# A change to a kernel

A Trainium2 kernel in Tile for eight cores. Each change is traced through the code before it is run; then its result is given, and at the end why.

## The inputs

From the reference program:

~~~python
kernel_name = 'mk_adj_resnorm_d4_adj_256_d4dc5c'
~~~

The reference program's inputs, by name, type and shape, before any split over the cores:

~~~text
x: bfloat16 [4096, 256]
adj: bfloat16 [4096, 4096]
L0_gnn_Wqkv: bfloat16 [256, 768]
L0_gnn_bqkv: bfloat16 [768]
L0_gnn_Wout: bfloat16 [256, 256]
L0_gnn_bout: bfloat16 [256]
L0_gnn_graph_bias: bfloat16 [1, 1, 1]
L1_gnn_W: bfloat16 [256, 256]
L1_gnn_a: bfloat16 [512]
L2_gnn_W: bfloat16 [256, 256]
L2_gnn_b: bfloat16 [256]
L3_gnn_W: bfloat16 [256, 256]
~~~

## The kernel

This version passes the check below.

~~~python
from concourse import bass, mybir, masks
BF = mybir.dt.bfloat16
F32 = mybir.dt.float32
I32 = mybir.dt.int32
ALU = mybir.AluOpType
ACTF = mybir.ActivationFunctionType
AX = mybir.AxisListType
EPS = 1e-5
D_LO, D_HI = 1e-25, 1e30
AB_HI = 30.0
T = 4
R = 8
KV = 516
GROUP = [list(range(R))]
def input_shard_spec():
    return {"adj": (("core_a", "core_b", "hbm"), None)}
def kernel(tc, ins, outs):
    nc = tc.nc
    pid = nc.sync.partition_id()
    pidv = nc.vector.partition_id()
    out = outs[0]
    with tc.sbuf_pool(name="keep", bufs=1) as keep, tc.sbuf_pool(name="work", bufs=2) as work:
        ET = mybir.EngineType
        early = tc.manual_schedule(engines={ET.PE, ET.Activation, ET.DVE, ET.Pool, ET.SP})
        early.__enter__()
        nc.scalar.preload_act_table_set("natural_log_exp_and_others")
        xo = keep.tile([128, T, 256], BF, name="xo")
        nc.sync.dma_start(out=xo[:], in_=ins["x"][bass.ds(pid * 512, 512), :].rearrange("(t p) d -> p t d", p=128))
        wqkv = keep.tile([128, 2, 768], BF, name="wqkv")
        bqk = keep.tile([128, 4], BF, name="bqk")
        bvr = keep.tile([1, 256], BF, name="bvr")
        gb = keep.tile([128, 1], BF, name="gb")
        ident = keep.tile([128, 128], BF, name="ident")
        qblk = keep.tile([128, 2, T, 2, 128], BF, name="qblk")
        a12 = keep.tile([128, 2, 2], BF, name="a12")
        a12s = keep.tile([128, 4], BF, name="a12s")
        bias0 = keep.tile([128, 256], BF, name="bias0")
        bias2 = keep.tile([128, 256], BF, name="bias2")
        wout = keep.tile([128, 2, 256], BF, name="wout")
        w1 = keep.tile([128, 2, 260], BF, name="w1")
        w2n = keep.tile([128, 2, 256], BF, name="w2n")
        w3 = keep.tile([128, 2, 256], BF, name="w3")
        eps = keep.tile([128, 1], F32, name="eps")
        nc.vector.memset(eps[:], EPS)
        onesc = keep.tile([128, 1], BF, name="onesc")
        nc.vector.memset(onesc[:], 1.0)
        onesr = keep.tile([1, 128], BF, name="onesr")
        nc.vector.memset(onesr[:], 1.0)
        bqkf = keep.tile([128, 4], F32, name="bqkf")
        gbf = keep.tile([128, 1], F32, name="gbf")
        adjT = [keep.tile([128, R, 512], BF, name=f"adjT{t}") for t in range(T)]
        kvs_all = keep.tile([128, T, KV], BF, name="kvs")
        kvs = [kvs_all[:, t, :] for t in range(T)]
        kva = [keep.tile([128, R, KV], BF, name=f"kva{t}") for t in range(T)]
        s1 = [keep.tile([128, 259], BF, name=f"s1_{t}") for t in range(T)]
        e1 = [keep.tile([128, R, 260], BF, name=f"e1_{t}") for t in range(T)]
        s2 = [keep.tile([128, 258], BF, name=f"s2_{t}") for t in range(T)]
        s3 = [keep.tile([128, 256], BF, name=f"s3_{t}") for t in range(T)]
        s4 = [keep.tile([128, 256], BF, name=f"s4_{t}") for t in range(T)]
        cb = keep.tile([128, 512], F32, name="cb")
        eb = keep.tile([128, 512], BF, name="eb")
        xb = keep.tile([128, T, 256], F32, name="xb")
        xn = keep.tile([128, T, 256], BF, name="xn")
        x2p = keep.tile([128, T, 256], F32, name="x2p")
        deg = keep.tile([128, T], F32, name="deg")
        dinv = keep.tile([128, T], F32, name="dinv")
        dinv2 = keep.tile([128, T], F32, name="dinv2")
        av = keep.tile([128, T], F32, name="av")
        w2T = keep.tile([128, 2, 256], BF, name="w2T")
        wa1r = keep.tile([128, 2, 2, 128], BF, name="wa1r")
        bad = keep.tile([128, T], F32, name="bad")
        flag = keep.tile([1, 1], I32, name="flag")
        shared = [a[:] for g in (kva, e1) for a in g]
        adjq = ins["adj"].rearrange("(q p) c -> q p c", p=128)
        outv = out[:, :].rearrange("(r t p) f -> t p r f", r=R, p=128)
        def gather(dst, src, cc, k):
            dst = dst[:, :, 0:src.shape[-1]]
            inc = cc.remote_dma_broadcast_einops(dst, src[:], remote_sem=cc.sems[k], repeat="R p f -> S p R f")
            cc.wait_inc(cc.sems[k], inc, acquire=[dst])
        def rsqrt(o, i, bias):
            nc.scalar.activation(o, i, ACTF.Ln, bias=bias)
            nc.scalar.activation(o, o, ACTF.Exp, scale=-0.5)
        def ln_tiles():
            return work.tile([128, 6], F32, name="st"), work.tile([128, 2], F32, name="mv"), work.tile([128, 1], F32, name="rs")
        def layernorm(src_ap, dst):
            st, mv, rs = ln_tiles()
            nc.vector.bn_stats(out=st[:], in_=src_ap)
            nc.vector.bn_aggr(out=mv[:], in_=st[:])
            rsqrt(rs[:], mv[:, 1:2], eps[:])
            nc.vector.tensor_scalar(out=dst, in0=src_ap, scalar1=mv[:, 0:1], scalar2=rs[:], op0=ALU.subtract, op1=ALU.mult)
        def transposed_stages(psum, src_bf):
            tp = psum.tile([128, 2, 128], BF, name="xtp", tag="ep", bufs=1)
            for k in range(2):
                nc.tensor.transpose(tp[:, k, :], src_bf[:, k * 128:(k + 1) * 128], ident[:])
            yield
            xt = work.tile([128, 2, 128], BF, name="xt")
            nc.scalar.copy(xt[:], tp[:])
            return xt
        def transposed(psum, src_bf, tag="ep"):
            tp = psum.tile([128, 2, 128], BF, name="xtp", tag=tag, bufs=2 if tag == "tp" else 1)
            for k in range(2):
                nc.tensor.transpose(tp[:, k, :], src_bf[:, k * 128:(k + 1) * 128], ident[:])
            xt = work.tile([128, 2, 128], BF, name="xt")
            nc.scalar.copy(xt[:], tp[:])
            return xt
        def accumulators(psa):
            return [psa.tile([128, 512], F32, name="accs", tag=f"accs{q}", bufs=1) for q in range(T)]
        def l0_head(acc, t, slow):
            a4 = acc[:, 0:260].rearrange("p (h c) -> p h c", h=4)
            den = work.tile([128, 4], F32, name="den")
            nc.vector.tensor_copy(den[:], a4[:, :, 64])
            rc = work.tile([128, 4], F32, name="rc")
            nc.vector.reciprocal(rc[:], den[:])
            o = work.tile([128, 4, 64], BF, name="o")
            nc.vector.tensor_tensor(out=o[:], in0=a4[:, :, 0:64], in1=rc[:].unsqueeze(2).to_broadcast([128, 4, 64]), op=ALU.mult)
            if not slow:
                nc.vector.tensor_copy(deg[:, t:t + 1], acc[:, 260:261])
            return den, o
        def l0_epilogue(ps, den, o, t, slow, cc):
            ot = yield from transposed_stages(ps, o[:].rearrange("p h c -> p (h c)"))
            yield
            py = ps.tile([128, 256], F32, name="py", tag="ep", bufs=1)
            for k in range(2):
                nc.tensor.matmul(py[:], lhsT=ot[:, k, :], rhs=wout[:, k, :], start=(k == 0), stop=(k == 1))
            yield
            y = work.tile([128, 256], F32, name="y")
            nc.vector.tensor_tensor(out=y[:], in0=py[:], in1=xb[:, t, :], op=ALU.add)
            st, mv, rs = ln_tiles()
            nc.vector.bn_stats(out=st[:], in_=y[:])
            nc.vector.bn_aggr(out=mv[:], in_=st[:])
            yield
            yield
            rsqrt(rs[:], mv[:, 1:2], eps[:])
            yield
            nc.vector.tensor_scalar(out=xn[:, t, :], in0=y[:], scalar1=mv[:, 0:1], scalar2=rs[:], op0=ALU.subtract, op1=ALU.mult)
            yield
            x1T = yield from transposed_stages(ps, xn[:, t, :])
            yield
            pw = ps.tile([128, 258], F32, name="pw", tag="ep", bufs=1)
            for k in range(2):
                nc.tensor.matmul(pw[:], lhsT=x1T[:, k, :], rhs=w1[:, k, 0:258], start=(k == 0), stop=False, skip_group_check=True)
            for k in range(2):
                nc.tensor.matmul(pw[:, 256:258], lhsT=x1T[:, k, :], rhs=w1[:, k, 258:260], start=False, stop=(k == 1), skip_group_check=True)
            yield
            if slow:
                nc.vector.tensor_copy(av[:, t:t + 1], pw[:, 256:257])
                nc.vector.tensor_copy(s1[t][:, 0:256], pw[:, 0:256])
                nc.vector.memset(s1[t][:, 256:257], 1.0)
            else:
                B = work.tile([128, 1], F32, name="B")
                nc.scalar.activation(B[:], pw[:, 257:258], ACTF.Exp)
                nc.scalar.copy(s1[t][:, 256:257], B[:])
                nc.vector.tensor_scalar(out=s1[t][:, 0:256], in0=pw[:, 0:256], scalar1=B[:], scalar2=None, op0=ALU.mult)
            nc.vector.tensor_copy(s1[t][:, 257:258], pw[:, 257:258])
            nc.vector.tensor_tensor(out=s1[t][:, 258:259], in0=pw[:, 257:258], in1=s1[t][:, 257:258], op=ALU.subtract)
            gather(e1[t], s1[t], cc, 4 + t)
            if not slow:
                ok = work.tile([128, 6], F32, name="ok")
                nc.vector.tensor_copy(ok[:, 4:6], pw[:, 256:258])
                yield
                pb = ps.tile([128, 128], F32, name="pb", tag="ep", bufs=1)
                for k in range(2):
                    for x in range(2):
                        nc.tensor.matmul(pb[:], lhsT=wa1r[:, k, x, :], rhs=x1T[:, k, :], start=(k == 0 and x == 0), stop=(k == 1 and x == 1))
                yield
                c = slice(t * 128, (t + 1) * 128)
                nc.scalar.activation(eb[:, c], pb[:], ACTF.Exp, scale=-0.8)
                nc.vector.tensor_scalar(out=cb[:, c], in0=pb[:], scalar1=-0.8, scalar2=None, op0=ALU.mult)
                yield
                nc.gpsimd.tensor_tensor(out=ok[:, 4:6], in0=ok[:, 4:6], in1=ok[:, 4:6], op=ALU.mult)
                nc.gpsimd.tensor_scalar(out=ok[:, 4:6], in0=ok[:, 4:6], scalar1=AB_HI * AB_HI, scalar2=None, op0=ALU.is_lt)
                hi = work.tile([128, 4], F32, name="hi")
                nc.gpsimd.tensor_scalar(out=hi[:], in0=den[:], scalar1=D_HI, scalar2=None, op0=ALU.is_lt)
                nc.gpsimd.tensor_scalar(out=ok[:, 0:4], in0=den[:], scalar1=D_LO, scalar2=None, op0=ALU.is_gt)
                nc.gpsimd.tensor_tensor(out=ok[:, 0:4], in0=ok[:, 0:4], in1=hi[:], op=ALU.mult)
                nc.gpsimd.tensor_tensor(out=ok[:, 0:2], in0=ok[:, 0:2], in1=ok[:, 2:4], op=ALU.mult)
                nc.gpsimd.tensor_tensor(out=ok[:, 0:2], in0=ok[:, 0:2], in1=ok[:, 4:6], op=ALU.mult)
                nc.gpsimd.tensor_tensor(out=ok[:, 0:1], in0=ok[:, 0:1], in1=ok[:, 1:2], op=ALU.mult)
                nc.gpsimd.tensor_scalar(out=bad[:, t:t + 1], in0=ok[:, 0:1], scalar1=-1.0, scalar2=1.0, op0=ALU.mult, op1=ALU.add)
            yield
        def l1_epilogue(ps, acc, t, cc):
            rc = work.tile([128, 1], F32, name="rc1")
            nc.vector.reciprocal(rc[:], acc[:, 256:257])
            y = work.tile([128, 256], F32, name="y")
            nc.vector.scalar_tensor_tensor(out=y[:], in0=acc[:, 0:256], scalar=rc[:], in1=xn[:, t, :], op0=ALU.mult, op1=ALU.add)
            st, mv, rs = ln_tiles()
            nc.vector.bn_stats(out=st[:], in_=y[:])
            nc.vector.bn_aggr(out=mv[:], in_=st[:])
            yield
            rsqrt(rs[:], mv[:, 1:2], eps[:])
            yield
            nc.vector.tensor_scalar(out=xn[:, t, :], in0=y[:], scalar1=mv[:, 0:1], scalar2=rs[:], op0=ALU.subtract, op1=ALU.mult)
            yield
            x2T = transposed(ps, xn[:, t, :], "tp")
            yield
            pz = ps.tile([128, 256], F32, name="pz", tag=("acc", "ep")[t % 2], bufs=1)
            for k in range(2):
                nc.tensor.matmul(pz[:], lhsT=x2T[:, k, :], rhs=w2T[:, k, :], start=(k == 0), stop=(k == 1))
            yield
            nc.vector.tensor_scalar(out=s2[t][:, 0:256], in0=pz[:], scalar1=dinv2[:, t:t + 1], scalar2=None, op0=ALU.mult)
            nc.gpsimd.tensor_copy(s2[t][:, 256:258], bad[:, t:t + 1].to_broadcast([128, 2]))
            gather(kva[t], s2[t], cc, 8 + t)
            nc.gpsimd.tensor_tensor(out=x2p[:, t, :], in0=xn[:, t, :], in1=bias2[:], op=ALU.add)
            yield
        def l2_epilogue(ps, acc, t, cc):
            y = work.tile([128, 256], F32, name="y")
            nc.vector.scalar_tensor_tensor(out=y[:], in0=acc[:, 0:256], scalar=dinv2[:, t:t + 1], in1=x2p[:, t, :], op0=ALU.mult, op1=ALU.add)
            st, mv, rs = ln_tiles()
            nc.vector.bn_stats(out=st[:], in_=y[:])
            nc.vector.bn_aggr(out=mv[:], in_=st[:])
            rsqrt(rs[:], mv[:, 1:2], eps[:])
            nc.vector.tensor_scalar(out=xn[:, t, :], in0=y[:], scalar1=mv[:, 0:1], scalar2=rs[:], op0=ALU.subtract, op1=ALU.mult)
            yield
            yield
            yield
            yield
            x3T = transposed(ps, xn[:, t, :], "tp")
            yield
            yield
            pz = ps.tile([128, 256], F32, name="pz", tag=("acc", "ep")[t % 2], bufs=1)
            for k in range(2):
                nc.tensor.matmul(pz[:], lhsT=x3T[:, k, :], rhs=w3[:, k, :], start=(k == 0), stop=(k == 1))
            nc.vector.tensor_scalar(out=s3[t][:], in0=pz[:], scalar1=dinv[:, t:t + 1], scalar2=None, op0=ALU.mult)
            gather(e1[t], s3[t], cc, 12 + t)
            yield
        def l3_epilogue(ps, acc, t, cc):
            hr = work.tile([128, 256], F32, name="hr")
            nc.scalar.activation(hr[:], acc[:, 0:256], ACTF.Relu, scale=dinv[:, t:t + 1])
            y = work.tile([128, 256], F32, name="y")
            nc.vector.tensor_tensor(out=y[:], in0=hr[:], in1=xn[:, t, :], op=ALU.add)
            layernorm(y[:], s4[t][:])
            gather(kva[t], s4[t], cc, 16 + t)
            nc.sync.dma_start(out=outv[t], in_=kva[t][:, :, 0:256])
            yield
        def propagate(ps, psa, src, epilogue, cc, active, advance, middle=None):
            acc = accumulators(psa)
            def part(t, q, last=False):
                for r in range(R):
                    nc.tensor.matmul(acc[q][:, 0:256], lhsT=adjT[t][:, r, q * 128:(q + 1) * 128], rhs=src[t][:, r, 0:256], start=(t == 0 and r == 0), stop=(t == T - 1 and r == R - 1))
                    if r % 4 == 3:
                        advance()
            for t, q in ((0, 0), (0, 1), (1, 0), (1, 1), (0, 2), (0, 3)):
                part(t, q)
            if middle:
                middle()
            for q in range(T):
                if q >= 2:
                    part(1, q)
                for t in range(2, T):
                    part(t, q)
                active.append(epilogue(ps, acc[q], q, cc))
        def sum_flags(ps):
            pfl = ps.tile([1, R], F32, name="pfl", tag="ep", bufs=1)
            for t in range(T):
                nc.tensor.matmul(pfl[:], lhsT=onesc[:], rhs=kva[t][:, :, 256], start=(t == 0), stop=(t == T - 1))
            fl = work.tile([1, 1], F32, name="fl")
            nc.vector.tensor_reduce(out=fl[:], in_=pfl[:], op=ALU.add, axis=AX.X)
            nc.vector.tensor_copy(flag[:], fl[:])
        def tail_layers(ps, psa, cc, active, advance, middle=None):
            propagate(ps, psa, kva, l2_epilogue, cc, active, advance)
            propagate(ps, psa, e1, l3_epilogue, cc, active, advance, middle)
            while active:
                advance()
        def slow_path():
            with (tc.psum_pool(name="ps", bufs=2) as ps, tc.psum_pool(name="psa", bufs=1) as psa,
                  tc.sbuf_pool(name="slow", bufs=1) as sl,
                  tc.collective(replica_groups=GROUP, shared_outs=shared, sems=20) as cc):
                na = sl.tile([128, R, T, 128], BF, name="na")
                mk = sl.tile([128, R, T, 128], BF, name="mk")
                s = sl.tile([128, T, R, 128], F32, name="s")
                p = sl.tile([128, T, R, 128], BF, name="p")
                ones = sl.tile([128, 128], BF, name="ones")
                nc.vector.memset(ones[:], 1.0)
                def chunks():
                    for t in range(T):
                        for g in (0, 4):
                            yield t, g, s[:, t, g:g + 4, :], na[:, g:g + 4, t, :], mk[:, g:g + 4, t, :]
                def masked(sc, mc, big):
                    pen = sl.tile([128, 4, 128], F32, name="pen", bufs=2)
                    nc.vector.tensor_scalar(out=pen[:], in0=mc, scalar1=big, scalar2=-big, op0=ALU.mult, op1=ALU.add)
                    nc.vector.tensor_tensor(out=sc, in0=sc, in1=mc, op=ALU.mult)
                    nc.vector.tensor_tensor(out=sc, in0=sc, in1=pen[:], op=ALU.add)
                def softmax_sum(acc_ap, rhs):
                    m = sl.tile([128, 1], F32, name="m")
                    flat = s[:].rearrange("p t r c -> p (t r c)")
                    nc.vector.tensor_reduce(out=m[:], in_=flat, op=ALU.max, axis=AX.X)
                    nm = sl.tile([128, 1], F32, name="nm")
                    nc.vector.tensor_scalar(out=nm[:], in0=m[:], scalar1=-1.0, scalar2=None, op0=ALU.mult)
                    for t in range(T):
                        nc.scalar.activation(p[:, t], s[:, t], ACTF.Exp, bias=nm[:])
                    for t in range(T):
                        tp = ps.tile([128, R, 128], BF, name="ptp", tag="tp")
                        for r in range(R):
                            nc.tensor.transpose(tp[:, r, :], p[:, t, r, :], ident[:])
                        pT = sl.tile([128, R, 128], BF, name="pT", bufs=2)
                        nc.vector.tensor_copy(pT[:], tp[:])
                        for r in range(R):
                            nc.tensor.matmul(acc_ap, lhsT=pT[:, r, :], rhs=rhs(t, r), start=(t == 0 and r == 0), stop=(t == T - 1 and r == R - 1), skip_group_check=True)
                def drain(gen):
                    for _ in gen:
                        pass
                for t in range(T):
                    gather(kva[t], kvs[t], cc, t)
                for q in range(T):
                    nc.sync.dma_start(out=na[:].rearrange("p r t c -> p (r t c)"), in_=adjq[q])
                    nc.vector.tensor_scalar(out=mk[:], in0=na[:], scalar1=0.0, scalar2=None, op0=ALU.not_equal)
                    o4 = sl.tile([128, 260], F32, name="o4")
                    for hd in range(4):
                        pr, hh = hd // 2, hd % 2
                        for t, g, sc, nac, mc in chunks():
                            S = psa.tile([128, 4, 128], F32, name="Sq", tag="accs0")
                            for r in range(4):
                                nc.tensor.matmul(S[:, r, :], lhsT=qblk[:, pr, q, hh, :], rhs=kva[t][:, g + r, pr * 128:(pr + 1) * 128], start=True, stop=True, skip_group_check=True)
                            gba = sl.tile([128, 4, 128], F32, name="gba", bufs=2)
                            nc.vector.tensor_scalar(out=gba[:], in0=nac, scalar1=gbf[:], scalar2=None, op0=ALU.mult)
                            nc.vector.scalar_tensor_tensor(out=sc, in0=S[:], scalar=0.125, in1=gba[:], op0=ALU.mult, op1=ALU.add)
                            masked(sc, mc, 1e9)
                        acc = psa.tile([128, 512], F32, name="acch", tag="accs1")
                        softmax_sum(acc[:, 0:65], lambda t, r: kva[t][:, r, 256 + hd * 65:256 + (hd + 1) * 65])
                        nc.vector.tensor_copy(o4[:, hd * 65:(hd + 1) * 65], acc[:, 0:65])
                    den, o = l0_head(o4, q, True)
                    drain(l0_epilogue(ps, den, o, q, True, cc))
                bf = sl.tile([128, T, R, 2], F32, name="bf")
                for t in range(T):
                    nc.vector.tensor_copy(bf[:, t], e1[t][:, :, 257:259])
                for q in range(T):
                    nc.sync.dma_start(out=na[:].rearrange("p r t c -> p (r t c)"), in_=adjq[q])
                    nc.vector.tensor_scalar(out=mk[:], in0=na[:], scalar1=0.0, scalar2=None, op0=ALU.is_gt)
                    own = mk[:, bass.ds(pidv, 1), q, :]
                    nc.vector.tensor_tensor(out=own, in0=own, in1=ident[:].unsqueeze(1), op=ALU.max)
                    for t, g, sc, nac, mc in chunks():
                        S = psa.tile([128, 4, 128], F32, name="bq", tag="accs0")
                        for r in range(4):
                            for x in range(2):
                                dg = sl.tile([128, 128], BF, name="dg", bufs=2)
                                nc.vector.tensor_scalar(out=dg[:], in0=ident[:], scalar1=bf[:, t, g + r, x:x + 1], scalar2=None, op0=ALU.mult)
                                nc.tensor.matmul(S[:, r, :], lhsT=ones[:], rhs=dg[:], start=(x == 0), stop=(x == 1), skip_group_check=True)
                        z = sl.tile([128, 4, 128], F32, name="z", bufs=2)
                        nc.vector.tensor_scalar(out=z[:], in0=S[:], scalar1=av[:, q:q + 1], scalar2=None, op0=ALU.add)
                        nc.vector.scalar_tensor_tensor(out=sc, in0=z[:], scalar=0.2, in1=z[:], op0=ALU.mult, op1=ALU.max)
                        masked(sc, mc, 9e15)
                    acc = psa.tile([128, 512], F32, name="acch", tag="accs1")
                    softmax_sum(acc[:, 0:257], lambda t, r: e1[t][:, r, 0:257])
                    h1 = sl.tile([128, 257], F32, name="h1", tag=f"h1_{q}")
                    nc.vector.tensor_copy(h1[:], acc[:, 0:257])
                    drain(l1_epilogue(ps, h1, q, cc))
                active = []
                def advance():
                    for a in list(active):
                        drain(a)
                        active.remove(a)
                tail_layers(ps, psa, cc, active, advance)
        with tc.psum_pool(name="ps", bufs=2) as ps, tc.collective(replica_groups=GROUP, shared_outs=shared, sems=20) as cc:
            psa_open = tc.psum_pool(name="psa", bufs=1, reuse_waits="tile")
            with tc.sbuf_pool(name="m0p", bufs=1) as m0p:
                m0 = [m0p.tile([128, R, 512], BF, name=f"m0_{t}") for t in range(T)]
                fac = {}
                bbs = {}
                def factors_sum(t):
                    bbs[t] = work.tile([128, R], F32, name="bb", tag=f"bb{t}", bufs=1)
                    nc.vector.tensor_tensor(out=bbs[t][:], in0=e1[t][:, :, 257], in1=e1[t][:, :, 258], op=ALU.add)
                def factors(t):
                    if t not in bbs:
                        factors_sum(t)
                    bb = bbs[t]
                    Ff = work.tile([128, R], F32, name="Ff", tag=f"Ff{t}", bufs=1)
                    nc.scalar.activation(Ff[:], bb[:], ACTF.Exp, scale=-0.8)
                    lf = work.tile([128, R], F32, name="lf", tag=f"lf{t}", bufs=1)
                    nc.vector.tensor_scalar(out=lf[:], in0=bb[:], scalar1=-0.8, scalar2=None, op0=ALU.mult)
                    fac[t] = (Ff, lf)
                with tc.sbuf_pool(name="l0", bufs=1) as l0, tc.psum_pool(name="pss", bufs=2) as pss:
                    anat = [l0.tile([128, R, T, 128], BF, name="anat", tag="anat", bufs=2) for q in range(T)]
                    def load_adj(eng, q):
                        eng.dma_start(out=anat[q][:].rearrange("p r t c -> p (r t c)"), in_=adjq[q])
                    nc.scalar.dma_start(out=wqkv[:], in_=ins["L0_gnn_Wqkv"].rearrange("(k p) n -> p k n", p=128))
                    with nc.allow_non_contiguous_dma(reason="small vectors"):
                        nc.scalar.dma_start(out=bqk[:], in_=ins["L0_gnn_bqkv"][0:512].rearrange("(c p) -> p c", p=128))
                        nc.scalar.dma_start(out=bvr[:], in_=ins["L0_gnn_bqkv"][512:768].rearrange("(o n) -> o n", o=1))
                        nc.scalar.dma_start(out=gb[:], in_=ins["L0_gnn_graph_bias"].rearrange("a b c -> a (b c)").to_broadcast([128, 1]))
                    load_adj(nc.sync, 0)
                    nc.sync.dma_start(out=w1[:, :, 0:256], in_=ins["L1_gnn_W"].rearrange("(k p) n -> p k n", p=128))
                    nc.sync.dma_start(out=w2n[:], in_=ins["L2_gnn_W"].rearrange("(k p) n -> p k n", p=128))
                    with nc.allow_non_contiguous_dma(reason="small vector"):
                        nc.sync.dma_start(out=a12s[:], in_=ins["L1_gnn_a"].rearrange("(c p) -> p c", p=128))
                    masks.make_identity(nc, ident[:])
                    nc.vector.memset(qblk[:], 0.0)
                    nc.vector.memset(kvs_all[:, :, 256:516].rearrange("p t (h c) -> p t h c", h=4)[:, :, :, 64:65], 1.0)
                    wps = ps.tile([128, 512], F32, name="wps", tag="ep", bufs=1)
                    for _ in range(7):
                        nc.tensor.matmul(wps[:], lhsT=qblk[:, 0, 0, 0, :], rhs=qblk[:, 0, 0:2, :, :], start=True, stop=True)
                    xoT = l0.tile([128, 2, 512], BF, name="xoT")
                    for k in range(2):
                        tp = ps.tile([128, 512], BF, name="tp0", tag="tp")
                        for t in range(T):
                            nc.tensor.transpose(tp[:, t * 128:(t + 1) * 128], xo[:, t, k * 128:(k + 1) * 128], ident[:])
                        (nc.vector.tensor_copy if k == 0 else nc.scalar.copy)(xoT[:, k, :], tp[:])
                    nc.vector.tensor_copy(bqkf[:], bqk[:])
                    nc.vector.tensor_copy(gbf[:], gb[:])
                    steps = [(q, t) for q in range(T) for t in range(T)]
                    items = [(q, t, r) for (q, t) in steps for r in range(0, R, 2)]
                    tps, ees, nzs, mms, Ss, pes, pms, accs = {}, {}, {}, {}, {}, {}, {}, {}
                    PE_BIAS = (6,)
                    gbi = l0.tile([128, 2, 128], BF, name="gbi")
                    for i in range(2):
                        nc.vector.tensor_scalar(out=gbi[:, i, :], in0=ident[:], scalar1=gbf[:], scalar2=8.0, op0=ALU.mult, op1=ALU.mult)
                    def b_transpose(n):
                        if n < len(steps):
                            q, t = steps[n]
                            tps[n] = ps.tile([128, R, 128], BF, name="tpa", tag="tp")
                            for r in range(R):
                                nc.tensor.transpose(tps[n][:, r, :], anat[q][:, r, t, :], ident[:])
                    def b_copy(n):
                        if n < len(steps):
                            q, t = steps[n]
                            nc.vector.tensor_copy(adjT[t][:, :, q * 128:(q + 1) * 128], tps[n][:])
                    def b_exp(n):
                        if n < len(steps):
                            ees[n] = l0.tile([128, 6, 128], BF, name="ee", bufs=2)
                            nc.scalar.activation(ees[n][:, 0:6, :], tps[n][:, 0:6, :], ACTF.Exp, scale=gbf[:])
                    def b_nonzero(n):
                        if n < len(steps):
                            q, t = steps[n]
                            nzs[n] = l0.tile([128, R, 128], BF, name="nz", bufs=2)
                            nc.vector.tensor_scalar(out=nzs[n][:], in0=adjT[t][:, :, q * 128:(q + 1) * 128], scalar1=0.0, scalar2=None, op0=ALU.not_equal)
                    def b_mask(n):
                        if n < len(steps):
                            mms[n] = l0.tile([128, 6, 128], BF, name="mm", bufs=2)
                            nc.vector.tensor_tensor(out=mms[n][:, 0:6, :], in0=ees.pop(n)[:, 0:6, :], in1=nzs[n][:, 0:6, :], op=ALU.mult)
                    def b_mask1(n):
                        q, t = steps[n]
                        qc = slice(q * 128, (q + 1) * 128)
                        nc.gpsimd.tensor_scalar(out=m0[t][:, :, qc], in0=adjT[t][:, :, qc], scalar1=0.0, scalar2=None, op0=ALU.is_gt)
                    def own_mask1(n):
                        q, t = steps[n]
                        if t == q:
                            own = m0[t][:, bass.ds(pidv, 1), q * 128:(q + 1) * 128]
                            nc.vector.tensor_tensor(out=own, in0=own, in1=ident[:].unsqueeze(1), op=ALU.max)
                    def scores(n):
                        if n < len(items):
                            q, t, r = items[n]
                            Ss[n] = pss.tile([128, 4, 2, 128], F32, name="S", tag="S", bufs=2)
                            if r in PE_BIAS:
                                for i in range(2):
                                    for hh in range(2):
                                        nc.tensor.matmul(Ss[n][:, 2 * hh:2 * hh + 2, i, :], lhsT=anat[q][:, r + i, t, :], rhs=gbi[:], start=(i == 0), stop=False, skip_group_check=True)
                            for i in range(2):
                                for pr in range(2):
                                    for hh in range(2):
                                        pp = slice(hh * 64, hh * 64 + 64)
                                        nc.tensor.matmul(Ss[n][:, 2 * hh + pr, i, :], lhsT=kva[t][pp, r + i, pr * 128:(pr + 1) * 128], rhs=qblk[pp, pr, q, hh, :], start=(r not in PE_BIAS), stop=True, skip_group_check=True)
                    def expo(n):
                        pes[n] = l0.tile([128, 4, 2, 128], BF, name="pe", bufs=3)
                        nc.scalar.activation(pes[n][:], Ss.pop(n)[:], ACTF.Exp, scale=0.125)
                    def mask(n):
                        q, t, r = items[n]
                        pms[n] = l0.tile([128, 4, 2, 128], BF, name="pm", bufs=4)
                        nc.vector.tensor_tensor(out=pms[n][:], in0=pes.pop(n)[:], in1=(nzs if r in PE_BIAS else mms)[n // 4][:, r:r + 2, :].unsqueeze(1).to_broadcast([128, 4, 2, 128]), op=ALU.mult)
                    def values(n):
                        q, t, r = items[n]
                        if t == 0 and r == 0:
                            accs[q] = ps.tile([128, 261], F32, name="acc", tag="acc", bufs=1)
                        acc, pm = accs[q], pms.pop(n)
                        for i in range(2):
                            first, last = (t == 0 and r + i == 0), (t == T - 1 and r + i == R - 1)
                            for hd in range(4):
                                nc.tensor.matmul(acc[:, hd * 65:(hd + 1) * 65], lhsT=pm[:, 2 * (hd % 2) + hd // 2, i, :], rhs=kva[t][:, r + i, 256 + hd * 65:256 + (hd + 1) * 65], start=(first and hd == 0), stop=last, skip_group_check=True)
                            nc.tensor.matmul(acc[:, 260:261], lhsT=adjT[t][:, r + i, q * 128:(q + 1) * 128], rhs=onesc[:], start=False, stop=last, skip_group_check=True)
                    pk0 = pss.tile([128, 2, 128], F32, name="pk0", tag="S", bufs=2)
                    pkr = pss.tile([128, 2, 512], F32, name="pkr", tag="S", bufs=2)
                    def keys(dst, c0, c1):
                        for pr in range(2):
                            for k in range(2):
                                nc.tensor.matmul(dst[:, pr, 0:c1 - c0], lhsT=wqkv[:, k, 256 + pr * 128:256 + (pr + 1) * 128], rhs=xoT[:, k, c0:c1], start=(k == 0), stop=(k == 1), skip_group_check=True)
                    def key_bias(src, t0, t1):
                        for pr in range(2):
                            nc.vector.tensor_scalar(out=kvs_all[:, t0:t1, pr * 128:(pr + 1) * 128], in0=src[:, pr, 0:(t1 - t0) * 128].rearrange("p (t c) -> p t c", t=t1 - t0), scalar1=bqkf[:, 2 + pr:3 + pr], scalar2=None, op0=ALU.add)
                    def own_v(t, tag):
                        pv = ps.tile([128, 256], F32, name="pv", tag=tag, bufs=1)
                        for k in range(2):
                            nc.tensor.matmul(pv[:], lhsT=xoT[:, k, t * 128:(t + 1) * 128], rhs=wqkv[:, k, 512:768], start=(k == 0), stop=False)
                        nc.tensor.matmul(pv[:], lhsT=onesr[:], rhs=bvr[:], start=False, stop=True)
                        v4 = kvs[t][:, 256:516].rearrange("p (h c) -> p h c", h=4)
                        nc.scalar.copy(v4[:, :, 0:64], pv[:].rearrange("p (h c) -> p h c", h=4))
                    def own_q(q0, q1):
                        n = (q1 - q0) * 128
                        for pr in range(2):
                            pq = ps.tile([128, q1 - q0, 128], F32, name="pq", tag="acc" if q0 + pr == 0 else "ep", bufs=1)
                            for k in range(2):
                                nc.tensor.matmul(pq[:], lhsT=wqkv[:, k, pr * 128:(pr + 1) * 128], rhs=xoT[:, k, q0 * 128:q1 * 128], start=(k == 0), stop=(k == 1))
                            yield
                            for hh in range(2):
                                pp = slice(hh * 64, hh * 64 + 64)
                                if pr == 0:
                                    nc.vector.tensor_scalar(out=qblk[pp, pr, q0:q1, hh, :], in0=pq[pp, :, :], scalar1=bqkf[pp, pr:pr + 1], scalar2=None, op0=ALU.add)
                                else:
                                    nc.scalar.activation(qblk[pp, pr, q0:q1, hh, :], pq[pp, :, :], ACTF.Identity, bias=bqkf[pp, pr:pr + 1])
                            yield
                    keys(pk0, 0, 128)
                    key_bias(pk0, 0, 1)
                    own_v(0, "ep")
                    gather(kva[0], kvs[0], cc, 0)
                    for _ in own_q(0, 1):
                        pass
                    keys(pkr, 128, 512)
                    key_bias(pkr, 1, 4)
                    for t in range(1, T):
                        own_v(t, ("acc", "ep")[t % 2])
                        gather(kva[t], kvs[t], cc, t)
                    b_transpose(0)
                    b_exp(0)
                    b_copy(0)
                    b_nonzero(0)
                    b_mask(0)
                    scores(0)
                    b_transpose(1)
                    load_adj(nc.gpsimd, 1)
                    with nc.allow_non_contiguous_dma(reason="small vectors"):
                        nc.gpsimd.dma_start(out=bias0[:], in_=ins["L0_gnn_bout"].rearrange("(o n) -> o n", o=1).to_broadcast([128, 256]))
                        nc.gpsimd.dma_start(out=bias2[:], in_=ins["L2_gnn_b"].rearrange("(o n) -> o n", o=1).to_broadcast([128, 256]))
                    nc.gpsimd.dma_start(out=wout[:], in_=ins["L0_gnn_Wout"].rearrange("(k p) n -> p k n", p=128))
                    nc.gpsimd.dma_start(out=w3[:], in_=ins["L3_gnn_W"].rearrange("(k p) n -> p k n", p=128))
                    def later_weights():
                        yield from own_q(1, T)
                        for t in range(T):
                            nc.gpsimd.tensor_tensor(out=xb[:, t, :], in0=xo[:, t, :], in1=bias0[:], op=ALU.add)
                        nc.vector.tensor_copy(a12[:], a12s[:].rearrange("p (s k) -> p k s", s=2))
                        w1T = l0.tile([128, 2, 256], BF, name="w1T")
                        for (src, dst) in ((w1, w1T), (w2n, w2T)):
                            tp = ps.tile([128, 2, 256], BF, name="tpw", tag="ep", bufs=1)
                            for a in range(2):
                                for b in range(2):
                                    nc.tensor.transpose(tp[:, b, a * 128:(a + 1) * 128], src[:, a, b * 128:(b + 1) * 128], ident[:])
                            yield
                            nc.vector.tensor_copy(dst[:], tp[:])
                            yield
                        for k in range(2):
                            pa = ps.tile([128, 2], F32, name="pa", tag="ep", bufs=1)
                            for c in range(2):
                                nc.tensor.matmul(pa[:], lhsT=w1T[:, c, k * 128:(k + 1) * 128], rhs=a12[:, c, :], start=(c == 0), stop=(c == 1))
                            yield
                            nc.vector.tensor_copy(w1[:, k, 256:258], pa[:])
                            nc.vector.tensor_tensor(out=w1[:, k, 258:260], in0=pa[:], in1=w1[:, k, 256:258], op=ALU.subtract)
                            for x in range(2):
                                nc.vector.tensor_copy(wa1r[:, k, x, :], w1[:, k, 256 + 2 * x:257 + 2 * x].to_broadcast([128, 128]))
                            yield
                    load_adj(nc.sync, 2)
                    load_adj(nc.sync, 3)
                    extra = None
                    def finish_values(m):
                        values(m)
                        q = items[m][0]
                        if m % 16 == 15:
                            return l0_epilogue(ps, *l0_head(accs[q], q, False), q, False, cc)
                    for n, (q, t, r) in enumerate(items):
                        st, i = n // 4, n % 4
                        scores(n + 1)
                        expo(n)
                        fresh = finish_values(n - 2) if n > 1 else None
                        if i == 0:
                            b_copy(st + 1)
                            if st > 3:
                                own_mask1(st - 4)
                        mask(n)
                        if i == 1:
                            b_transpose(st + 2)
                            b_nonzero(st + 1)
                        elif i == 2:
                            b_exp(st + 1)
                        elif i == 3:
                            b_mask(st + 1)
                            b_mask1(st)
                        if n == 55:
                            factors_sum(0)
                            factors_sum(1)
                        if n == 58:
                            factors(0)
                            factors(1)
                        if n == 2:
                            fresh = later_weights()
                        if fresh:
                            extra = fresh
                        elif extra:
                            next(extra, None)
                    finish_values(len(items) - 2)
                    last = finish_values(len(items) - 1)
                def degree_scales():
                    rsqrt(dinv[:], deg[:], 0.0)
                    yield
                    zz = work.tile([128, T], F32, name="zz")
                    nc.vector.tensor_scalar(out=zz[:], in0=deg[:], scalar1=0.0, scalar2=None, op0=ALU.is_equal)
                    dd = work.tile([128, T], F32, name="dd")
                    nc.vector.tensor_tensor(out=dd[:], in0=deg[:], in1=zz[:], op=ALU.add)
                    yield
                    rsqrt(dd[:], dd[:], 0.0)
                    yield
                    yield
                    nc.vector.tensor_scalar(out=zz[:], in0=zz[:], scalar1=-1.0, scalar2=1.0, op0=ALU.mult, op1=ALU.add)
                    nc.vector.tensor_tensor(out=dinv2[:], in0=dd[:], in1=zz[:], op=ALU.mult)
                with tc.sbuf_pool(name="l1", bufs=1, reuse_waits="tile") as l1:
                    psa = psa_open.__enter__()
                    acc = accumulators(psa)
                    def prepare(task):
                        t, r, q0, q1 = task
                        if t not in fac:
                            factors(t)
                        c, n = slice(q0 * 128, q1 * 128), (q1 - q0) * 128
                        pf = l1.tile([128, 2, n], BF, name="pf", tag="pf", bufs=5)
                        for i in range(2):
                            if (r + i) % 3 == 1:
                                rl = l1.tile([128, n], F32, name="rl", tag="rl", bufs=2)
                                nc.scalar.activation(rl[:], cb[:, c], ACTF.Relu, bias=fac[t][1][:, r + i:r + i + 1])
                                nc.scalar.activation(pf[:, i, :], rl[:], ACTF.Exp)
                            elif r + i == 6:
                                nc.gpsimd.tensor_scalar(out=pf[:, i, :], in0=eb[:, c], scalar1=fac[t][0][:, r + i:r + i + 1], scalar2=1.0, op0=ALU.mult, op1=ALU.max)
                        return pf
                    def products(t, r2, q0, q1, pm):
                        for r in (r2, r2 + 1):
                            for q in range(q0, q1):
                                nc.tensor.matmul(acc[q][:, 0:257], lhsT=pm[:, r - r2, (q - q0) * 128:(q - q0 + 1) * 128], rhs=e1[t][:, r, 0:257], start=(t == 0 and r == 0), stop=(t == T - 1 and r == R - 1))
                    active = [last]
                    def staged(gen, delay):
                        for _ in range(delay):
                            yield
                        yield from gen
                    def advance():
                        for g in list(active):
                            try:
                                next(g)
                            except StopIteration:
                                active.remove(g)
                    pairs = range(0, R, 2)
                    tasks = [(0, r, 0, 3) for r in pairs] + [(1, r, 0, 3) for r in (0, 2)]
                    late = len(tasks)
                    tasks += [(0, r, 3, 4) for r in pairs] + [(1, r, 3, 4) for r in (0, 2)] + [(1, r, 0, 4) for r in (4, 6)]
                    tasks += [(t, r, 0, 2) for t in (2, 3) for r in pairs]
                    half = len(tasks)
                    tasks += [(t, r, 2, 4) for t in (2, 3) for r in pairs]
                    pfs, masked = {}, []
                    def apply_mask(t, r, q0, q1, pf):
                        c = slice(q0 * 128, q1 * 128)
                        pm = l1.tile([128, 2, (q1 - q0) * 128], BF, name="pm1", tag="pm1", bufs=4)
                        nc.vector.tensor_tensor(out=pm[:], in0=pf[:], in1=m0[t][:, r:r + 2, c], op=ALU.mult)
                        return t, r, q0, q1, pm
                    for k, task in enumerate(tasks):
                        if k == late:
                            while active:
                                advance()
                            active.append(degree_scales())
                            own_mask1(len(steps) - 1)
                        for a in range(k, min(k + 3, len(tasks) if k >= late else late)):
                            if a not in pfs:
                                pfs[a] = prepare(tasks[a])
                        t, r, q0, q1 = task
                        c, n, pf = slice(q0 * 128, q1 * 128), (q1 - q0) * 128, pfs.pop(k)
                        pfs[k] = None
                        for i in range(2):
                            if (r + i) % 3 != 1 and r + i != 6:
                                nc.vector.tensor_scalar(out=pf[:, i, :], in0=eb[:, c], scalar1=fac[t][0][:, r + i:r + i + 1], scalar2=1.0, op0=ALU.mult, op1=ALU.max)
                                advance()
                        if k:
                            masked.append(apply_mask(*unmasked))
                            advance()
                        if len(masked) > 1:
                            products(*masked.pop(0))
                        unmasked = (t, r, q0, q1, pf)
                        if k == half + 1:
                            active += [staged(l1_epilogue(ps, acc[0], 0, cc), 2), staged(l1_epilogue(ps, acc[1], 1, cc), 4)]
                    masked.append(apply_mask(*unmasked))
                    while masked:
                        products(*masked.pop(0))
                    active += [l1_epilogue(ps, acc[2], 2, cc), l1_epilogue(ps, acc[3], 3, cc)]
            tail_layers(ps, psa, cc, active, advance, lambda: sum_flags(ps))
            psa_open.__exit__(None, None, None)
            early.__exit__(None, None, None)
        need = nc.values_load(flag[0:1, 0:1], min_val=0, max_val=4096)
        with tc.If(need > 0):
            slow_path()
~~~

## The check

Each version is built for the chip and then run in the instruction-level simulator with its race detector on. The run must end, and the outputs must be finite and agree with the reference within bounds. A version can fail by a data race, a semaphore race, a deadlock, NaN or inf, wrong values, a read of memory that it has not written, or a refusal by the build. The simulator fills memory that was never written with NaN and refuses most reads of bytes that still belong to an earlier tile. Tile gives a tile its slot at its first write; tiles of one tag take their slots in the order in which the code first writes them, while other ready work may be reordered; a deadlock over slots is found when the kernel is built.

## Change 1, to the kernel above

~~~diff
--- before.py
+++ after.py
@@ -108,13 +108,13 @@
         def l0_head(acc, t, slow):
             a4 = acc[:, 0:260].rearrange("p (h c) -> p h c", h=4)
             den = work.tile([128, 4], F32, name="den")
+            rc = work.tile([128, 4], F32, name="rc")
+            nc.vector.reciprocal(rc[:], a4[:, :, 64])
             nc.vector.tensor_copy(den[:], a4[:, :, 64])
-            rc = work.tile([128, 4], F32, name="rc")
-            nc.vector.reciprocal(rc[:], den[:])
+            if not slow:
+                nc.vector.tensor_copy(deg[:, t:t + 1], acc[:, 260:261])
             o = work.tile([128, 4, 64], BF, name="o")
             nc.vector.tensor_tensor(out=o[:], in0=a4[:, :, 0:64], in1=rc[:].unsqueeze(2).to_broadcast([128, 4, 64]), op=ALU.mult)
-            if not slow:
-                nc.vector.tensor_copy(deg[:, t:t + 1], acc[:, 260:261])
             return den, o
         def l0_epilogue(ps, den, o, t, slow, cc):
             ot = yield from transposed_stages(ps, o[:].rearrange("p h c -> p (h c)"))
@@ -125,47 +125,50 @@
             yield
             y = work.tile([128, 256], F32, name="y")
             nc.vector.tensor_tensor(out=y[:], in0=py[:], in1=xb[:, t, :], op=ALU.add)
+            yield
             st, mv, rs = ln_tiles()
             nc.vector.bn_stats(out=st[:], in_=y[:])
+            yield
             nc.vector.bn_aggr(out=mv[:], in_=st[:])
             yield
-            yield
-            rsqrt(rs[:], mv[:, 1:2], eps[:])
+            nc.scalar.activation(rs[:], mv[:, 1:2], ACTF.Ln, bias=eps[:])
+            yield
+            nc.scalar.activation(rs[:], rs[:], ACTF.Exp, scale=-0.5)
             yield
             nc.vector.tensor_scalar(out=xn[:, t, :], in0=y[:], scalar1=mv[:, 0:1], scalar2=rs[:], op0=ALU.subtract, op1=ALU.mult)
             yield
+            yield
             x1T = yield from transposed_stages(ps, xn[:, t, :])
             yield
-            pw = ps.tile([128, 258], F32, name="pw", tag="ep", bufs=1)
+            pw = ps.tile([128, 386], F32, name="pw", tag="ep", bufs=1)
             for k in range(2):
-                nc.tensor.matmul(pw[:], lhsT=x1T[:, k, :], rhs=w1[:, k, 0:258], start=(k == 0), stop=False, skip_group_check=True)
+                nc.tensor.matmul(pw[:, 0:258], lhsT=x1T[:, k, :], rhs=w1[:, k, 0:258], start=(k == 0), stop=False, skip_group_check=True)
             for k in range(2):
                 nc.tensor.matmul(pw[:, 256:258], lhsT=x1T[:, k, :], rhs=w1[:, k, 258:260], start=False, stop=(k == 1), skip_group_check=True)
-            yield
+            if not slow:
+                for k in range(2):
+                    for x in range(2):
+                        nc.tensor.matmul(pw[:, 258:386], lhsT=wa1r[:, k, x, :], rhs=x1T[:, k, :], start=False, stop=(k == 1 and x == 1), skip_group_check=True)
+            yield
+            c = slice(t * 128, (t + 1) * 128)
             if slow:
                 nc.vector.tensor_copy(av[:, t:t + 1], pw[:, 256:257])
+                nc.vector.tensor_copy(s1[t][:, 256:257], onesc[:])
+                nc.vector.tensor_copy(s1[t][:, 257:258], pw[:, 257:258])
                 nc.vector.tensor_copy(s1[t][:, 0:256], pw[:, 0:256])
-                nc.vector.memset(s1[t][:, 256:257], 1.0)
             else:
                 B = work.tile([128, 1], F32, name="B")
                 nc.scalar.activation(B[:], pw[:, 257:258], ACTF.Exp)
-                nc.scalar.copy(s1[t][:, 256:257], B[:])
+                nc.scalar.activation(s1[t][:, 256:257], pw[:, 257:258], ACTF.Exp)
+                nc.scalar.activation(eb[:, c], pw[:, 258:386], ACTF.Exp, scale=-0.8)
+                nc.vector.tensor_copy(s1[t][:, 257:258], pw[:, 257:258])
                 nc.vector.tensor_scalar(out=s1[t][:, 0:256], in0=pw[:, 0:256], scalar1=B[:], scalar2=None, op0=ALU.mult)
-            nc.vector.tensor_copy(s1[t][:, 257:258], pw[:, 257:258])
             nc.vector.tensor_tensor(out=s1[t][:, 258:259], in0=pw[:, 257:258], in1=s1[t][:, 257:258], op=ALU.subtract)
             gather(e1[t], s1[t], cc, 4 + t)
             if not slow:
                 ok = work.tile([128, 6], F32, name="ok")
+                nc.vector.tensor_scalar(out=cb[:, c], in0=pw[:, 258:386], scalar1=-0.8, scalar2=None, op0=ALU.mult)
                 nc.vector.tensor_copy(ok[:, 4:6], pw[:, 256:258])
-                yield
-                pb = ps.tile([128, 128], F32, name="pb", tag="ep", bufs=1)
-                for k in range(2):
-                    for x in range(2):
-                        nc.tensor.matmul(pb[:], lhsT=wa1r[:, k, x, :], rhs=x1T[:, k, :], start=(k == 0 and x == 0), stop=(k == 1 and x == 1))
-                yield
-                c = slice(t * 128, (t + 1) * 128)
-                nc.scalar.activation(eb[:, c], pb[:], ACTF.Exp, scale=-0.8)
-                nc.vector.tensor_scalar(out=cb[:, c], in0=pb[:], scalar1=-0.8, scalar2=None, op0=ALU.mult)
                 yield
                 nc.gpsimd.tensor_tensor(out=ok[:, 4:6], in0=ok[:, 4:6], in1=ok[:, 4:6], op=ALU.mult)
                 nc.gpsimd.tensor_scalar(out=ok[:, 4:6], in0=ok[:, 4:6], scalar1=AB_HI * AB_HI, scalar2=None, op0=ALU.is_lt)
@@ -495,6 +498,7 @@
                                 else:
                                     nc.scalar.activation(qblk[pp, pr, q0:q1, hh, :], pq[pp, :, :], ACTF.Identity, bias=bqkf[pp, pr:pr + 1])
                             yield
+                            yield
                     keys(pk0, 0, 128)
                     key_bias(pk0, 0, 1)
                     own_v(0, "ep")
@@ -533,6 +537,7 @@
                             yield
                             nc.vector.tensor_copy(dst[:], tp[:])
                             yield
+                            yield
                         for k in range(2):
                             pa = ps.tile([128, 2], F32, name="pa", tag="ep", bufs=1)
                             for c in range(2):
@@ -542,7 +547,8 @@
                             nc.vector.tensor_tensor(out=w1[:, k, 258:260], in0=pa[:], in1=w1[:, k, 256:258], op=ALU.subtract)
                             for x in range(2):
                                 nc.vector.tensor_copy(wa1r[:, k, x, :], w1[:, k, 256 + 2 * x:257 + 2 * x].to_broadcast([128, 128]))
-                            yield
+                            if k == 0:
+                                yield
                     load_adj(nc.sync, 2)
                     load_adj(nc.sync, 3)
                     extra = None
~~~

### Trace

1. Hunks in order.
 - `l0_head`: `reciprocal` reads `a4[:, :, 64]` directly, and the `deg` copy moves ahead of `o`.
 - `l0_epilogue`: yields are moved and added, and `rsqrt` is split into its Ln and Exp.
 - `pw` grows from 258 to 386 columns. The `pb` product goes to `pw[:, 258:386]`, and tile `pb` (tag "ep") disappears.
 - `s1` columns 256 and 257, `eb` and `cb` are written in a new order.
 - `own_q`: one more yield per `pr`.
 - `later_weights`: one more yield per weight, and the yield after `k == 1` is dropped.

2. `l0_head`. `rc` is written by `nc.vector.reciprocal(rc[:], a4[:, :, 64])`, which is a VectorE read of PSUM with one tensor input and is legal. `den` is still written before the return. In the slow path `acc` is `o4`, an SBUF tile of 260 columns, and the `deg` copy stays under `if not slow`. The values are the same as before.

3. `pw`: 386 fp32 columns are 1544 bytes, under the 2048 of a bank. Could the new group lose a partial sum? Only `pw[:, 0:258]` with k = 0 has start set. The Trainium skill's PSUM page states that such a matmul clears the bits of the whole bank on the quadrants written, and that later matmuls without it overwrite where the bit is clear and add where it is set. So in columns 258:386 the first of the four `start=False` products overwrites and the other three add. TensorE matmuls complete in program order, so the clear comes first. The arithmetic holds.

4. Readers of `pw`. In the fast path ScalarE makes `B`, `s1` column 256 and `eb`; VectorE makes column 257, columns 0:256, column 258 and later `cb` and `ok`. Column 258 reads `s1[t][:, 257:258]`, written earlier on the fast path by `tensor_copy` and on the slow path likewise. `onesc` is a [128, 1] tile set to 1.0. ScalarE and VectorE share a bank here, and Tile orders same-bank accesses of two engines. All 259 columns precede `gather`. Nothing fails in this block itself.

5. The generators depend on the number of `next` calls, so the item loop is counted. `if n == 2: fresh = later_weights()` then runs `extra = fresh` without a `next`. From n = 3, `elif extra: next(extra, None)` advances once per item. `finish_values(n - 2)` returns a new epilogue when `m % 16 == 15`, with m = 15 first, so at n = 17. There `extra = fresh` replaces the generator. `later_weights` therefore gets n = 3 to 16, which is 14 calls.

6. Calls needed before the change: `own_q(1, T)` has 2 yields for each of two `pr`, so 4; two weights give 2 each, reaching 8; then each `k` gives 2. Call 9 issues `pa` for k = 0, call 10 its copies, call 11 `pa` for k = 1, call 12 its copies. Twelve fit in 14.

7. Calls needed after the change: `own_q` has 3 yields per `pr`, so 6. Call 7 runs the `xb` adds and the w1 transposes, call 8 copies `w1T`, call 9 is empty. Call 10 transposes `w2n`, call 11 copies `w2T`, call 12 is empty. Call 13 (n = 15) issues `pa` for k = 0. Call 14 (n = 16) writes `w1[:, 0, 256:260]` and `wa1r[:, 0]`, then yields at `if k == 0: yield`. Call 15 would issue `pa` for k = 1, and call 16 would write `w1[:, 1, 256:258]`, `w1[:, 1, 258:260]` and `wa1r[:, 1, x, :]`. Dropping the last yield saves nothing, since it followed the work.

8. Could another place resume the generator? `extra` is the only name that holds it, and n = 17 overwrites it; `active` starts as `[last]`. Does another line write those columns? The DMA into w1 is `out=w1[:, :, 0:256]`, and no memset of `w1` or `wa1r` exists. So columns 256:260 of k = 1 and all of `wa1r[:, 1]` stay unwritten.

9. The first reader: the epilogue of q = 0 is set at n = 17 and advanced from n = 18. Its yields are 1 and 2 around the transpose copy, 3 `py`, 4 `y`, 5 and 6 the statistics, 7 Ln, 8 Exp, 9 and 10 around `xn`, 11 and 12 the second transpose, 13 `pw`. Call 13, n = 30, issues `rhs=w1[:, k, 0:258]` with k = 1, whose columns 256:258 nobody wrote. The next products read `w1[:, 1, 258:260]` and `wa1r[:, 1, x, :]`. These are unwritten bytes, filled with NaN.

10. The same count applied to the epilogues. The new body needs call 14 for `s1`, `gather` and `ok`, and call 15 for the GpSimd chain that ends in `bad[:, t:t + 1]`. For q = 0 the calls are n = 18 to 32, which is 15, and for q = 1 n = 34 to 48, again 15. For q = 2 the generator is set at n = 49 and gets n = 50 to 63, only 14. Then `last` belongs to q = 3, and q = 2 is dropped. `bad[:, 2:3]` is never written, yet `l1_epilogue` copies `bad[:, t:t + 1]` for t = 2 into `s2`. The old body had 14 yields with `bad` in call 14, which just fitted.

11. Remaining places: `factors_sum(1)` at n = 55 needs the q = 1 gather, issued in call 14 at n = 47, which is in time. `qblk` for q = 1 to 3 is complete by call 5, n = 7, before `scores(16)` at n = 15. `wa1r` is read only by the fast path.

12. Weighing. Both faults are fixed by the Python trace, so they hold on every schedule. The one met first is the read of `w1[:, 1, 256:258]` by the `pw` matmul of q = 0; the unwritten `bad[:, 2:3]` comes later. NaN values would follow from that read, but the unwritten read itself precedes them. The forecast is a failure by a read of memory never written.

Verdict before the run: it reads memory that it has not written, or goes out of bounds (chance of passing: 3 in 100).

### Result

The version read memory that it had not written, or went out of bounds.

~~~text
concourse.bass_interp.WorkerFailure: Worker process crashed during simulation: 1 (exit code 1), 2 (exit code 1), 3 (exit code 1), 4 (exit code 1), 6 (exit code 1), 7 (exit code 1), 8 (exit code 1)
Worker 1 raised RuntimeError: Attempt to read data for sbuf tensor w1_120 (id: 18) accessed memory that's partially uninitialized
(The other workers' errors are in this exception's `raised`, and on stderr.)
~~~

## Trying a fix

Step 7 found it: the message's w1_120, partially uninitialized, is w1 with columns 256:260 of k = 1 unwritten, since 16 calls are needed and 14 given. Step 10's bad[:, 2:3] is the same slip. The repair supplies two earlier calls and keeps q = 2's generator alive.

~~~diff
--- before.py
+++ after.py
@@ -582,5 +582,5 @@
                             factors(0)
                             factors(1)
-                        if n == 2:
+                        if n == 0:
                             fresh = later_weights()
                         if fresh:
@@ -624,5 +624,5 @@
                             for q in range(q0, q1):
                                 nc.tensor.matmul(acc[q][:, 0:257], lhsT=pm[:, r - r2, (q - q0) * 128:(q - q0 + 1) * 128], rhs=e1[t][:, r, 0:257], start=(t == 0 and r == 0), stop=(t == T - 1 and r == R - 1))
-                    active = [last]
+                    active = [extra, last]
                     def staged(gen, delay):
                         for _ in range(delay):
~~~

Set at n = 0, later_weights gets n = 1 to 16, exactly its 16 calls, so w1 and wa1r are whole before n = 30. The q = 2 generator enters active and runs its call 15, writing bad[:, 2:3] before l1_epilogue. The tiles den and ok have two slots each, so q = 3 need not wait for q = 2. The remaining risks are the earlier query products in tag ep and a hidden fault in the merged pw bank. Chance of passing: 88 in 100.

The patched version passed the check.

The pass confirms that the two hunks together suffice; neither was run alone, and the patched version was not run on a chip. The patch cures the fault: the missing writes of `w1` and `bad[:, 2:3]` are now issued. Every added yield stays. It gives up the start at n = 2 and runs the last GpSimd chain of q = 2 after the item loop. Dropping the second yield of `own_q` would also fit `later_weights()`.

## Why change 1 failed

The rule comes from the code: a dropped generator never issues its remaining instructions. Before the change a margin of two calls protected the weights, while the q = 2 epilogue fitted with none to spare.

A chip would be harmed too. Nothing else writes those columns, so stale SBUF bytes would serve as weights, and the slow path reads the same tile.

The trace in hindsight. The forecast was right. Step 7 decided it, by counting 16 needed calls against the 14 of step 5. One detail of step 9 is off: yields 9 and 10 do not stand around `xn`, since both follow it; its counts stand. The deciding steps 5, 7 and 8 hold.

The second fault, found in step 10, is real by the code but was not seen in a run, since the simulation of change 1 stopped earlier. The patched version does not have it: `active = [extra, last]` carries the q = 2 generator past the item loop, and `advance()` finishes it.

To carry over. When yields are added to a generator that a loop advances once per trip and then replaces or leaves unfinished at its end, count the calls it needs against the calls it gets, and check what its undone tail would have written.
